# A change to a kernel

A Trainium2 kernel in raw Bass. Each change is traced through the code before it is run; then its result is given, and at the end why.

## The inputs

The reference program's inputs, by name, type and shape:

~~~text
L0_attn_x: float32 [8, 256, 128]
L0_attn_W_in: float32 [552, 128]
L0_attn_W_dt: float32 [256, 8]
L0_attn_b_dt: float32 [256]
L0_attn_A_log: float32 [256, 16]
L0_attn_D: float32 [256]
L0_attn_conv_w: float32 [256, 1, 4]
L0_attn_conv_b: float32 [256]
L0_attn_W_out: float32 [128, 256]
L0_attn_ln_g: float32 [128]
L0_attn_ln_b: float32 [128]
L0_ffn_Wq: float32 [128, 128]
L0_ffn_routers: float32 [255, 128]
L0_ffn_leaf_keys: float32 [256, 128]
L0_ffn_leaf_values: float32 [256, 128]
L0_ffn_Wout_w: float32 [128, 128]
L0_ffn_Wout_b: float32 [128]
L1_attn_Wq: float32 [4, 128, 128]
L1_attn_Wk: float32 [4, 128, 128]
L1_attn_Wv: float32 [4, 128, 128]
L1_attn_Wg: float32 [4, 128, 128]
L1_attn_Wo: float32 [4, 128, 128]
L1_attn_W1: float32 [4, 128, 256]
L1_attn_W2: float32 [4, 256, 128]
L1_attn_ln_scale: float32 [128]
L1_attn_ln_bias: float32 [128]
L1_attn_gn_scale: float32 [4, 128]
L1_attn_gn_bias: float32 [4, 128]
L1_ffn_Wg: float32 [128, 8]
L1_ffn_bg: float32 [8]
L1_ffn_W1: float32 [8, 128, 128]
L1_ffn_b1: float32 [8, 128]
L1_ffn_W2: float32 [8, 128, 128]
L1_ffn_b2: float32 [8, 128]
~~~

## The kernel

This version passes the check below. Parts that the changes do not touch are left out, as marked.

~~~python
from contextlib import ExitStack
import numpy as np
import concourse.bass as bass
from concourse import mybir
F32 = mybir.dt.float32
BF16 = mybir.dt.bfloat16
ALU = mybir.AluOpType
ACT = mybir.ActivationFunctionType
AX = mybir.AxisListType.X
P = 128
D = 128
B, S = 8, 256
T = B * S // P
G = 4
GT = T // G
GC = GT * P
EPS = 1e-5
NSTATE = 16
STATE_PAIRS = NSTATE // 2
ROUNDS = 4 * STATE_PAIRS
HALVES = 2
TAPS = 4
RANK = 8
DEPTH = 8
LEAVES = 1 << DEPTH
LOW_LEVELS = 5
LAYERS = 4
HEADS, DH = 8, 16
CHUNK = 64
CHUNKS = GC // CHUNK
SEQ_CHUNKS = S // CHUNK
PARITY, PAIR = 2, 4
EXPERTS = 8
def offsets(*parts):
    at, out = 0, {}
    for name, width in parts:
        out[name] = slice(at, at + width)
        at += width
    return out, at
WA, WA_W = offsets(("x", 256), ("z", 256), ("bc", 32), ("dtin", P), ("dtw", 256), ("tap", TAPS * 256),
                   ("out", 256), ("conv_b", 2), ("b_dt", 2), ("alog", 2 * NSTATE), ("dskip", 2),
                   ("ln_g", D), ("ln_b", D))
WB, WB_W = offsets(("q", D), ("routers", LEAVES), ("values", LEAVES), ("wout", D), ("bias", D))
WD, WD_W = offsets(("w1", EXPERTS * D), ("w2", EXPERTS * D), ("b1", EXPERTS), ("gate", EXPERTS),
                   ("bg", EXPERTS), ("b2", D))
WL, WL_W = offsets(("qk", 4 * P), ("v", P), ("g", P), ("wo", P), ("gn", 2 * P), ("w1", 2 * P), ("w2", 2 * P))
CS, CS_W = offsets(("ident", P), ("causal", CHUNK), ("same_head", P), ("parity", PARITY), ("pair", 2),
# ... lines 48 to 73 left out
def selectors():
    sel = np.zeros((P, 2 * NSTATE, P), np.float32)
    for s in range(2 * NSTATE):
        for part in range(3):
            sel[s + 32 * part, s] = 1.0
    return sel.reshape(P, -1)
class Steps:
    def __init__(self, eng, sem):
        self.eng, self.sem, self.n = eng, sem, 0
    def put(self, ins):
        ins.then_inc(self.sem, 1)
        self.n += 1
    def settle(self):
        self.eng.wait_ge(self.sem, self.n)
class Counter:
    def __init__(self):
        self.n = 0
    def next(self):
        self.n += 1
        return self.n
class PerGroup:
    def __init__(self, sem, per, primed):
        self.sem, self.per, self.primed = sem, per, primed
    def at(self, layer, g, k=None):
        turn, ahead = layer
        count = (turn + ahead + self.primed) * self.per * G + self.per * g + (self.per if k is None else k)
        assert count > 0
        return self.sem, count
class Results:
    def __init__(self, sems):
        self.sems = sems
    def at(self, layer, g, k):
        return self.sems[g], k
SCHEDULE = (
    (0.192, "stats1", 0), (0.399, "norm1", 0), (0.533, "turn1", 0), (0.816, "rotate", 0), (1.087, "spread", 0),
    (1.142, "spread", 1), (1.309, "keys", 0), (1.296, "scores", 0), (1.515, "values", 0), (1.012, "gate", 0),
    (1.516, "scores", 1), (1.562, "states", 0), (1.957, "mix", 0), (2.010, "gather", 0), (2.068, "heads", 0),
    (2.295, "square", 0), (2.509, "var", 0), (2.835, "unit", 0), (3.161, "out_turn", 0), (3.276, "scale", 0),
    (3.447, "out", 0), (3.507, "stats2", 0), (3.532, "norm2", 0), (3.912, "ffn_turn", 0), (4.053, "ffn_up", 0),
    (4.152, "ffn_down", 0),)
def layer_order():
    placed = sorted(((g + t) % G, g + t, what, k, g) for g in range(G) for t, what, k in SCHEDULE)
    return [(what, k, g, int(at < G)) for _, at, what, k, g in placed]
LAYER = layer_order()
TREE_SCHEDULE = (
# ... lines 119 to 121 left out
FIRST_STEPS_AT, FIRST_STEPS_SCALE = 13.25, 1.00
TREE_STEPS = {what for _, what in TREE_SCHEDULE}
OPENING = [(what, k, g, 0) for _, what, k, g in sorted(
    [(g + t, what, 0, g) for g in range(G) for t, what in TREE_SCHEDULE]
    + [(FIRST_STEPS_AT + FIRST_STEPS_SCALE * (g + t), what, k, g) for g in range(G) for t, what, k in SCHEDULE if g + t < G])]
POWERS = [(what, g) for what, _, g, _ in OPENING
           if what in ("t1", "g_stats", "b_stats", "t2_stats", "rx_stats", "stats1", "stats2", "var")]
POWER_OF = {(norm, g): G + 1 + POWERS.index((what, g)) for g in range(G) for what, norm in (
    ("g_stats", "o_norm"), ("b_stats", "b_norm"), ("t2_stats", "t2_norm"), ("rx_stats", "rx_norm"))}
EXPERT_SCHEDULE = (
# ... lines 132 to 137 left out
LAST_TAILS = [(g + t, what, k, g) for g in range(G) for t, what, k in SCHEDULE if g + t >= G]
ENDING = [(what, k, g, 0) for _, what, k, g in sorted(
    LAST_TAILS + [(g + t, what, k, g) for g in range(G) for t, what, k in EXPERT_SCHEDULE])]
EXPERT_STEPS = {what for _, what, _ in EXPERT_SCHEDULE}
HIDDEN = [(g, k) for what, k, g, _ in ENDING if what == "hidden"]
RESULTS = [(g, k) for what, k, g, _ in ENDING if what == "expert"]
HIDDEN_SLOTS = 4
TURNED = [t for t in range(ROUNDS) if t % 2 == 1]
FLIP_AHEAD = 6
def fill_order():
    fills = []
    for q in range(2 * ROUNDS):
        turn, h = divmod(q, 2)
        g, place = divmod(turn + FLIP_AHEAD // 2, STATE_PAIRS)
        if h == 0 and place == 0 and 0 < g < G:
            fills.append(("flip", g, 0))
        fills.append(("turned" if turn in TURNED else "rows", turn, h))
        if q == 1:
            fills.append(("flip", 0, 0))
    return fills
FILL_ORDER = fill_order()
FILL_OF = {(turn, h): n for n, (what, turn, h) in enumerate(FILL_ORDER) if what != "flip"}
FLIP_OF = {g: n for n, (what, g, _) in enumerate(FILL_ORDER) if what == "flip"}
ROWS_BEFORE = [sum(t not in TURNED for t in range(turn)) for turn in range(ROUNDS + 1)]
def four_blocks(nc, x, wa, wb, wl, wd, lnc, const, sel, out):
    with ExitStack() as ctx:
        def sbuf(name, width, dtype=F32):
            return ctx.enter_context(nc.sbuf_tensor(name, [P, width], dtype))
        def sem(name):
            return ctx.enter_context(nc.semaphore(name))
        X = sbuf("X", T * D)
        Wa, Wb, Wl, Wd = sbuf("Wa", WA_W), sbuf("Wb", WB_W), sbuf("Wl", WL_W), sbuf("Wd", WD_W)
        Cs = sbuf("Cs", CS_W)
# ... lines 171 to 179 left out
        ident = Cs[:, CS["ident"]]
        st3, mv3 = st[:].rearrange("p (t s) -> p t s", s=6), mv[:].rearrange("p (t s) -> p t s", s=2)
        X3 = X[:].rearrange("p (t d) -> p t d", d=D)
        psum = ctx.enter_context(nc.psum_tensor("psum", [P, 8 * GC], F32))
        bank = [psum[:, i * GC:(i + 1) * GC] for i in range(8)]
        ARENA = 37400
        arena = sbuf("arena", ARENA)
        top = [0]
        def take(width):
            top[0] += width
            assert top[0] <= ARENA, top[0]
            return arena[:, top[0] - width:top[0]]
        Xn = take(T * D)
        T1 = take(T * D)
        Z = take(HALVES * 2048).rearrange("p (h c) -> p h c", h=HALVES)
# ... lines 195 to 197 left out
        U = take(HALVES * 2048).rearrange("p (h c) -> p h c", h=HALVES)
# ... lines 199 to 224 left out
        Bn3, T23 = Bn.rearrange("p (t d) -> p t d", d=D), T2.rearrange("p (t d) -> p t d", d=D)
        top[0] = 0
        R, Hn, Ht = take(T * D), take(T * D), take(T * D)
        Kt = take(4 * (SEQ_CHUNKS - 1) * P).rearrange("p (b n) -> p b n", b=4)
        States = take(4 * (SEQ_CHUNKS - 1) * P).rearrange("p (b n) -> p b n", b=4)
        Th, Yt, Gyt = take(2 * GC), take(2 * GC), take(2 * GC)
        Ft = take(2 * 2 * GC)
# ... lines 232 to 236 left out
        Ka = take(2 * CHUNKS * P).rearrange("p (c n) -> p c n", n=P)
        Qr = take(2 * GC)
        Tc = take(2 * GT * 2 * D).rearrange("p (t a d) -> p t a d", t=2 * GT, a=2)
        Ts = take(2 * GT * 2 * D).rearrange("p (t a d) -> p t a d", t=2 * GT, a=2)
        Va = take(2 * CHUNKS * P).rearrange("p (c n) -> p c n", n=P)
# ... lines 242 to 273 left out
        lp_turned, lp_rows, b_proj, t2_ready, t2_normed, xb_ready = (
            sem("lp_turned"), sem("lp_rows"), sem("b_proj"), sem("t2_ready"), sem("t2_normed"), sem("xb_ready"))
        def per_group(name, per=1, primed=0):
            return PerGroup(sem(name), per, primed)
        r_new, vd_zero, r_normed, xc_ready = sem("r_new"), sem("vd_zero"), sem("r_normed"), sem("xc_ready")
        r_new_in = PerGroup(r_new, 1, 0)
        r_newer = PerGroup(r_new, 1, 1)
        c_normed, c_turned, hn_rows = per_group("c_normed"), per_group("c_turned"), per_group("hn_rows", 1, 1)
        proj, rotated, summed = per_group("proj", 2), per_group("rotated", 4), per_group("summed", 2)
        v_done, v_ready = per_group("v_done"), per_group("v_ready", 1, 1)
        g_done, th_ready, sg_ready = per_group("g_done"), per_group("th_ready"), per_group("sg_ready", 1, 1)
        k_spread, q_spread = per_group("k_spread"), per_group("q_spread")
        kq_turned = per_group("kq_turned", 2, 1)
        k_turned, k_tokens = per_group("k_turned", 2), per_group("k_tokens", 2, 1)
        scores, masked = per_group("scores", 4), per_group("masked", 4, 1)
        state_done, states = per_group("state_done", 2), per_group("states", 2, 1)
        added, yt_rows, y_turned = per_group("added", 1, 1), per_group("yt_rows", 1, 1), per_group("y_turned")
        centred, squared, y_unit = per_group("centred", 1, 1), per_group("squared"), per_group("y_unit")
        gy_turned, gy_affine, gy_rows = per_group("gy_turned"), per_group("gy_affine", 1, 1), per_group("gy_rows")
        wo_done, r_mid = per_group("wo_done"), per_group("r_mid", 1, 1)
        f_normed, f_turned, f_rows = per_group("f_normed"), per_group("f_turned"), per_group("f_rows", 1, 1)
        w1_done, gelu_ready, w2_done = per_group("w1_done", 2), per_group("gelu_ready", 2, 1), per_group("w2_done")
        primed = (hn_rows, kq_turned, v_ready, sg_ready, k_tokens, masked, states, added, yt_rows, centred,
                  gy_affine, r_mid, f_rows, gelu_ready)
        FILLS = {
            "turn1": ((0, hn_rows, 1),), "heads": ((0, centred, 1),), "out_turn": ((0, gy_affine, 1),),
            "ffn_turn": ((0, f_rows, 1),),
            "rotate": ((4, rotated, 2), (1, rotated, 4)), "spread": ((5, k_spread, 1), (4, q_spread, 1)),
            "values": ((1, v_ready, 1),), "gate": ((1, sg_ready, 1),),
            "keys": ((7, k_tokens, 1), (5, k_tokens, 2)), "states": ((5, states, 1), (7, states, 2)),
            "mix": ((6, yt_rows, 1),), "out": ((4, r_mid, 1),), "ffn_up": ((4, gelu_ready, 1), (7, gelu_ready, 2)), "ffn_down": ((7, r_newer, 1),)}
        d_normed, d_turned, d_rows, logits_done, shifted, exps, chosen, oh_turned, oh_rows = (
            per_group("d_normed"), per_group("d_turned"), per_group("d_rows"), per_group("expert_logits"),
# ... lines 307 to 311 left out
        def group(g):
            return slice(g * GC, (g + 1) * GC)
        def tile(t):
            return slice(t * P, (t + 1) * P)
        def split_levels(eng, own, tiles, low, high):
            for level in range(low, high):
                n = 1 << level
                now, then = (LpA, LpB) if level % 2 else (LpB, LpA)
                right, left = then[:, tiles, 1:2 * n:2], then[:, tiles, 0:2 * n:2]
                own.put(eng.tensor_tensor(right, now[:, tiles, 0:n], Gates[:, tiles, n - 1:2 * n - 1], ALU.mult))
                own.settle()
                ins = eng.tensor_tensor(left, now[:, tiles, 0:n], right, ALU.subtract)
                if level < high - 1:
                    own.put(ins)
                    own.settle()
            return ins
        c_dram = nc.dram_tensor("c_rows_by_state", (NSTATE, T * P), F32).ap()
# ... lines 329 to 380 left out
        def _(pool):
            own = Steps(pool, pol)
            norms = Counter()
            def rstd(g):
                pool.wait_ge(var_ready, norms.next())
                own.put(pool.tensor_tensor(ve[:, g * GT:(g + 1) * GT], mv3[:, g * GT:(g + 1) * GT, 1], eps[:, 0:GT], ALU.add))
                own.settle()
                pool.tensor_tensor(rs[:, g * GT:(g + 1) * GT], ve[:, g * GT:(g + 1) * GT], mhalf[:, 0:GT],
                                   ALU.pow).then_inc(rstd_ready, 1)
            def rstd_and_shift(g):
                tiles = slice(g * GT, (g + 1) * GT)
                pool.wait_ge(var_ready, norms.next())
                own.put(pool.tensor_tensor(ve[:, tiles], mv3[:, tiles, 1], eps[:, 0:GT], ALU.add))
                own.put(pool.tensor_tensor(shift[:, tiles], zeros[:, 0:GT], mv3[:, tiles, 0], ALU.subtract))
                own.settle()
                own.put(pool.tensor_tensor(rs[:, tiles], ve[:, tiles], mhalf[:, 0:GT], ALU.pow))
                own.settle()
                pool.tensor_tensor(shift[:, tiles], shift[:, tiles], rs[:, tiles], ALU.mult).then_inc(rstd_ready, 1)
# ... lines 399 to 441 left out
            def tree_step(what, g):
# ... lines 443 to 459 left out
                if what == "o_norm":
                    pool.wait_ge(o_normed, g + 1)
                    pool.tensor_tensor(xg, xg, T13[:, g * GT:(g + 1) * GT, :], ALU.add).then_inc(xa_ready, 1)
                if what == "t2_norm":
                    pool.wait_ge(t2_normed, g + 1)
                    pool.tensor_tensor(xg, xg, T23[:, g * GT:(g + 1) * GT, :], ALU.add).then_inc(xb_ready, 1)
            def layer_steps(order, turn):
                for what, part, g, ahead in order:
# ... lines 468 to 471 left out
                    if what == "spread":
# ... lines 473 to 476 left out
                        for e in range(2):
                            ins = pool.tensor_tensor(to[:, :, :, e], to[:, :, :, e], other[:, :, :, 1 - e], ALU.add)
                            if e == 0:
                                own.put(ins)
                        ins.then_inc(summed.sem, 1)
                    if what == "var":
                        cols = slice(g * 96 + 64, g * 96 + 96)
                        pool.wait_ge(var_ready, norms.next())
                        pool.tensor_tensor(gst[:, cols], gst[:, cols], mhalf[:], ALU.pow).then_inc(rstd_ready, 1)
            for step in OPENING:
                if step[0] in TREE_STEPS:
# ... lines 488 to 492 left out
            for step in ENDING:
# ... lines 494 to 499 left out
                if what == "r_norm":
                    pool.wait_ge(r_normed, g + 1)
                    pool.tensor_tensor(xg, xg, Hn3[:, g * GT:(g + 1) * GT, :], ALU.add).then_inc(xc_ready, 1)
                if what == "t_norm":
                    pool.wait_ge(t3_normed, g + 1)
                    pool.tensor_tensor(xg, xg, T33[:, g * GT:(g + 1) * GT, :], ALU.add).then_inc(xd_ready, 1)
        @block.scalar
        def _(act):
            own = Steps(act, act_steps)
            act.wait_ge(pads, 2)
            def input_rows(g):
                act.wait_ge(a_turned, g + 1)
                act.copy(Xt3[:, 2 * g:2 * g + 2, TAPS - 1:], bank[g % 2].rearrange("p (b s) -> p b s", b=2)).then_inc(a_rows, 1)
# ... lines 513 to 554 left out
            def decays(turn, h):
                g, pair = divmod(turn, STATE_PAIRS)
                act.wait_ge(scanned, turn * 2 + h + 1)
                seq = "p (b s) -> p b s"
                for e in range(2):
                    ins = act.activation(
                        Da[:, h, group(e)].rearrange(seq, s=S)[:, :, 1:],
                        Dt[:, h, group(g)].rearrange(seq, s=S)[:, :, 1:], ACT.Exp,
                        scale=Aneg[:, 2 * pair + e + h * NSTATE:2 * pair + e + h * NSTATE + 1])
                ins.then_inc(da_ready, 1)
            def keep_flip(g):
                act.wait_ge(flipped, g + 1)
                if g == 0:
                    act.wait_ge(c_out, 16 * G)
                act.copy(Flip[g % 2], row_buffer[FLIP_OF[g] % 3]).then_inc(flip_ready, 1)
            def token_products(n, part):
                g, pair = divmod(TURNED[n], STATE_PAIRS)
                if n >= 2:
                    act.wait_ge(b_rows, 2 * TURNED[n - 2] + 2)
                act.wait_ge(flip_ready, g + 1)
                act.wait_ge(bt_ready, 1)
                for k in range(GT):
                    column = (g * GT + k) * 2 * NSTATE + 2 * pair + part
                    ins = act.activation(Wslot[n % 2][:, part, k, :], Flip[g % 2][:, k * 256:(k + 1) * 256], ACT.Identity,
                                         scale=Bt_rows[:, column:column + 1])
                ins.then_inc(w_ready, 1)
# ... lines 581 to 591 left out
            def normalise(dst3, src3, what, g, done):
                act.wait_ge(rstd_ready, POWER_OF[what, g])
                for t in range(g * GT, (g + 1) * GT):
                    ins = act.activation(dst3[:, t, :], src3[:, t, :], ACT.Identity, bias=shift[:, t:t + 1], scale=rs[:, t:t + 1])
                ins.then_inc(done, 1)
            def tree_step(what, g):
# ... lines 598 to 605 left out
                if what == "b_turn":
                    act.wait_ge(b_turned, g + 1)
                    act.copy(Bt[:, group(g)], bank[g % 2]).then_inc(b_rows_t, 1)
                if what == "logits":
                    for t in range(2 * g, 2 * g + 2):
                        act.wait_ge(logits, t + 1)
                        act.activation(Gates[:, 2 * t:2 * t + 2, :], bank[2 + t % 2], ACT.Sigmoid).then_inc(gated, 1)
                if what == "lp":
                    for h in range(2):
                        act.wait_ge(lp_turned, 2 * g + h + 1)
                        act.copy(LpT[:, g, h, :], bank[4 + h]).then_inc(lp_rows, 1)
            act.wait_ge(lnc_in, 16)
            act.wait_ge(const_in, 16)
            def layer_steps(order, turn):
                for what, part, g, ahead in order:
# ... lines 621 to 623 left out
                    if what == "turn1":
                        act.wait_ge(*c_turned.at(layer, g))
                        act.activation(Ht[:, group(g)], bank[0], ACT.Identity, bias=Lnc[:, 1:2],
                                       scale=Lnc[:, 0:1]).then_inc(hn_rows.sem, 1)
                    if what == "values":
                        act.wait_ge(vd_zero, 1)
                        act.wait_ge(*v_done.at(layer, g))
                        act.wait_ge(*added.at(layer, g - 2))
                        for a in range(PARITY):
                            half_rows = slice(CHUNK * a, CHUNK * a + CHUNK)
                            dst = Va[half_rows, chunks, :].rearrange("p c (j w) -> p (c j) w", j=PAIR)[:, :, DH * a:DH * a + DH]
                            ins = act.copy(dst, bank[FILLS[what][0][0]][half_rows, :].rearrange("p (c i) -> p c i", i=DH))
                            if a == 0:
                                own.put(ins)
                        ins.then_inc(v_ready.sem, 1)
                    if what == "gate":
                        act.wait_ge(*g_done.at(layer, g))
                        act.activation(Th[:, half], bank[FILLS[what][0][0]], ACT.Tanh, scale=0.5).then_inc(th_ready.sem, 1)
                    if what == "spread":
                        copies, masks, done = ((Ka, "parity", k_spread), (Qp, "pair", q_spread))[part]
                        act.wait_ge(*kq_turned.at(layer, g, part + 1))
                        act.wait_ge(*added.at(layer, g - 2))
                        rows = bank[FILLS[what][part][0]]
                        for i in range(2):
# ... lines 648 to 652 left out
                        if part == 1:
                            ins = act.copy(Qr[:, half], rows)
                        ins.then_inc(done.sem, 1)
                    if what == "keys":
                        for b in range(2):
                            act.wait_ge(*k_turned.at(layer, g, b + 1))
                            act.copy(Kt[:, g % 2 * 2 + b, :], bank[FILLS[what][b][0]][:, 0:(SEQ_CHUNKS - 1) * P]).then_inc(k_tokens.sem, 1)
                    if what == "gather":
                        act.wait_ge(*added.at(layer, g))
                        act.copy(Yt[:, half], bank[FILLS["mix"][0][0]]).then_inc(yt_rows.sem, 1)
                    if what == "square":
                        act.wait_ge(*centred.at(layer, g))
                        act.square(Ys, Yc[:, group(g)]).then_inc(squared.sem, 1)
                    if what == "out_turn":
                        act.wait_ge(*gy_turned.at(layer, g))
                        if g == 0:
                            act.wait_ge(gn_in, turn * 32 + 32 * (ahead + 1))
                        act.activation(Gyt[:, half], bank[0], ACT.Identity, bias=Gn[:, 1:2], scale=Gn[:, 0:1]).then_inc(gy_affine.sem, 1)
                    if what == "ffn_turn":
                        act.wait_ge(*f_turned.at(layer, g))
# ... lines 673 to 714 left out
        def _(dve):
# ... lines 716 to 718 left out
            def stats(src3, g):
                tiles = range(g * GT, (g + 1) * GT)
                for t in tiles:
                    own.put(dve.bn_stats(st3[:, t, :], src3[:, t, :]))
                own.settle()
                own.put(dve.memset(scratch[:, 0:1], 0.0))
                for t in tiles:
                    ins = dve.bn_aggr(mv3[:, t, :], st3[:, t, :])
                    if t < tiles[-1]:
                        own.put(ins)
                ins.then_inc(var_ready, 1)
                due[g] = norms.next()
            def normalise(dst3, src3, g, done):
                dve.wait_ge(rstd_ready, due.pop(g))
                tiles = range(g * GT, (g + 1) * GT)
                for t in tiles:
                    ins = dve.tensor_scalar(dst3[:, t, :], src3[:, t, :], mv3[:, t, 0:1], rs[:, t:t + 1], ALU.subtract, ALU.mult)
                    if t < tiles[-1]:
                        own.put(ins)
                ins.then_inc(done, 1)
# ... lines 739 to 787 left out
            def gate_rows(g, h):
                dve.wait_ge(hc_used, 2 * STATE_PAIRS * (g + 1) + h + 1)
                zz = Z[:, h, group(g)]
                dve.tensor_tensor(zz, bank[h], zz, ALU.mult).then_inc(y_gated, 1)
            def rows_of(turn, h):
                return row_buffer[FILL_OF[turn, h] % 3]
            def input_products(turn):
                g = turn // STATE_PAIRS
                for h in range(HALVES):
                    dve.wait_ge(b_rows, turn * 2 + h + 1)
                    rows = rows_of(turn, h).rearrange("p (e c) -> p e c", e=2)
                    dtu = Dtu[:, h, group(g)].unsqueeze(1).broadcast_to((P, 2, GC))
                    dve.tensor_tensor(rows, dtu, rows, ALU.mult).then_inc(b_used, 1)
# ... lines 801 to 817 left out
            def tree_step(what, g):
# ... lines 819 to 848 left out
                if what == "b_proj":
                    dve.wait_ge(b_proj, g + 1)
                    bias = Wb[:, WB["bias"]].unsqueeze(1).broadcast_to((P, GT, D))
                    dve.tensor_tensor(T23[:, tiles, :], bank[6 + g % 2].rearrange("p (t d) -> p t d", d=D),
                                      bias, ALU.add).then_inc(t2_ready, 1)
                if what == "t2_stats":
                    dve.wait_ge(t2_ready, g + 1)
# ... lines 856 to 865 left out
            def layer_steps(order, turn):
                for what, part, g, ahead in order:
# ... lines 868 to 874 left out
                        normalise(Hn3, R3, g, c_normed.sem)
                    if what == "rotate":
                        dve.wait_ge(*kq_turned.at(layer, g - 2))
                        for b in range(2):
                            dve.wait_ge(*proj.at(layer, g, b + 1))
                            tiles = slice(g % 2 * GT + 2 * b, g % 2 * GT + 2 * b + 2)
                            for dst, table in ((Tc, "turn_cos"), (Ts, "turn_sin")):
                                dve.tensor_tensor(dst[:, tiles].rearrange("p t a d -> p (t a d)"), bank[FILLS[what][b][0]],
                                                  Cs[:, CS[table]], ALU.mult).then_inc(rotated.sem, 1)
                    if what == "gate":
                        dve.wait_ge(*th_ready.at(layer, g))
                        dve.scalar_tensor_tensor(Sg[:, group(g)], Th[:, half], 1.0, bank[FILLS[what][0][0]], ALU.add, ALU.mult).then_inc(sg_ready.sem, 1)
                    if what == "scores":
                        by_query = "p (c j q) -> p c j q"
                        mask = Cs[:, CS["causal"]].unsqueeze(1).unsqueeze(1).broadcast_to((P, SEQ_CHUNKS, 2, CHUNK))
                        for t in range(2):
                            dve.wait_ge(*scores.at(layer, g, 2 * part + t + 1))
                            if part == t == 0:
                                dve.wait_ge(*added.at(layer, g - 1))
                            att = Att[:, SEQ_CHUNKS * part:SEQ_CHUNKS * (part + 1), 2 * CHUNK * t:2 * CHUNK * (t + 1)]
                            dve.tensor_tensor(att.rearrange("p c (j q) -> p c j q", q=CHUNK),
                                              bank[2 + t].rearrange(by_query, j=2, q=CHUNK), mask, ALU.mult).then_inc(masked.sem, 1)
                    if what == "states":
                        for b in range(2):
                            dve.wait_ge(*state_done.at(layer, g, b + 1))
                            if b == 0:
                                dve.wait_ge(*added.at(layer, g - 2))
                            width = (SEQ_CHUNKS - 1) * P
                            own_block = Cs[:, CS["same_head"]].unsqueeze(1).broadcast_to((P, SEQ_CHUNKS - 1, P))
                            dve.tensor_tensor(States[:, g % 2 * 2 + b, :].rearrange("p (c f) -> p c f", f=P),
                                              bank[FILLS[what][b][0]][:, 0:width].rearrange("p (c f) -> p c f", f=P),
                                              own_block, ALU.mult).then_inc(states.sem, 1)
                    if what == "heads":
                        dve.wait_ge(*y_turned.at(layer, g))
                        own.put(dve.tensor_reduce(sums, bank[0].rearrange(as3, i=DH), AX, ALU.add))
# ... lines 910 to 912 left out
                        dve.tensor_tensor(Yc[:, group(g)].rearrange(as3, i=DH), bank[0].rearrange(as3, i=DH),
                                          mean.unsqueeze(2).broadcast_to((P, 32, DH)), ALU.subtract).then_inc(centred.sem, 1)
                    if what == "var":
                        dve.wait_ge(*squared.at(layer, g))
                        own.put(dve.tensor_reduce(var, Ys.rearrange(as3, i=DH), AX, ALU.add))
                        own.settle()
                        dve.tensor_scalar(var, var, 1.0 / DH, EPS, ALU.mult, ALU.add).then_inc(var_ready, 1)
                        due["heads", g] = norms.next()
                    if what == "unit":
                        dve.wait_ge(rstd_ready, due.pop(("heads", g)))
                        y = Yc[:, group(g)].rearrange(as3, i=DH)
                        dve.tensor_tensor(y, y, var.unsqueeze(2).broadcast_to((P, 32, DH)), ALU.mult).then_inc(y_unit.sem, 1)
                    if what == "scale":
                        dve.wait_ge(*gy_affine.at(layer, g))
                        dve.wait_ge(*sg_ready.at(layer, g))
                        dve.tensor_tensor(Gyt[:, half], Gyt[:, half], Sg[:, group(g)], ALU.mult).then_inc(gy_rows.sem, 1)
                    if what == "out":
                        dve.wait_ge(*wo_done.at(layer, g))
                        dve.scalar_tensor_tensor(R[:, group(g)], bank[FILLS[what][0][0]], 0.5, R[:, group(g)], ALU.mult, ALU.add).then_inc(r_mid.sem, 1)
                    if what == "stats2":
                        dve.wait_ge(*r_mid.at(layer, g))
# ... lines 934 to 950 left out
            def step_of(ins):
                own.put(ins)
                own.settle()
            def spread(v):
                return v.unsqueeze(2).broadcast_to((P, GT, EXPERTS))
# ... lines 956 to 1009 left out
        def _(pe):
            def turn_tiles(dst, src3, g):
                for k in range(GT):
                    ins = pe.transpose(dst[:, tile(k)], src3[:, g * GT + k, :], ident)
                return ins
            def tokens(dst, rows, weights, width=D):
                for k in range(GT):
                    for i, (r, w) in enumerate(zip(rows, weights)):
                        ins = pe.matmul(dst[:, k * width:(k + 1) * width], r[:, tile(k)], w, start=i == 0,
                                        stop=i == len(rows) - 1)
                return ins
# ... lines 1021 to 1025 left out
            def turn_input(g):
                pe.wait_ge(a_normed, g + 1)
                if g >= 2:
                    pe.wait_ge(bc_rest, g - 1)
                turn_tiles(bank[g % 2], Xn3, g).then_inc(a_turned, 1)
# ... lines 1031 to 1063 left out
                ins = pe.matmul(bank[7][:, 256 + h * P:256 + (h + 1) * P], Wb[:, WB["values"]][:, tile(h)], Wb[:, WB["wout"]],
                                start=True, stop=True)
# ... lines 1066 to 1098 left out
            def skip_row(g, h):
                if g:
                    pe.wait_ge(y_gated, HALVES * (g - 1) + h + 1)
                pe.matmul(bank[h], DiagD[:, tile(h)], U[:, h, group(g)], start=True, stop=False, skip_group_check=True)
            def add_states(turn, h):
                pe.wait_ge(hc_ready, turn * 2 + (h + 5))
                for e in range(2):
                    ins = pe.matmul(bank[h], ident, Hc[:, h, group(e)], start=False, stop=False, skip_group_check=True)
                ins.then_inc(hc_used, 1)
# ... lines 1108 to 1162 left out
            def claim(what, i, layer, g):
                b, reader, k = FILLS[what][i]
                for event, of, at_group, nth in held.get(b, ()):
                    pe.wait_ge(*event.at(of, at_group, nth))
                held[b] = [(reader, layer, g, k)]
                return bank[b]
            def layer_steps(order, turn):
                for what, part, g, ahead in order:
# ... lines 1171 to 1173 left out
                    if what == "turn1":
                        pe.wait_ge(*c_normed.at(layer, g))
                        turn_tiles(claim(what, 0, layer, g), Hn3, g).then_inc(c_turned.sem, 1)
                    if what == "rotate":
                        pe.wait_ge(*hn_rows.at(layer, g))
                        if g == 0:
                            pe.wait_ge(qkvg_in, turn * 16 + 16 * (ahead + 1))
# ... lines 1181 to 1187 left out
                    if what == "spread":
                        pe.wait_ge(*summed.at(layer, g, part + 1))
                        dst = claim(what, part, layer, g)
                        for t in range(GT):
                            ins = pe.transpose(dst[:, tile(t)], Tc[:, g % 2 * GT + t, part, :], ident)
                        ins.then_inc(kq_turned.sem, 1)
                    if what == "values":
                        dst = claim(what, 0, layer, g)
                        for c in range(CHUNKS):
                            for a in range(PARITY):
                                cols = slice(g * GC + c * CHUNK, g * GC + (c + 1) * CHUNK)
                                ins = pe.matmul(dst[a * CHUNK:(a + 1) * CHUNK, c * CHUNK:(c + 1) * CHUNK], Ht[:, cols],
                                                Wl[:, WL["v"]][:, a * (D // 2):(a + 1) * (D // 2)], start=True, stop=True)
                        ins.then_inc(v_done.sem, 1)
                    if what == "gate":
                        pe.matmul(claim(what, 0, layer, g), Wl[:, WL["g"]], Ht[:, group(g)], start=True, stop=True).then_inc(g_done.sem, 1)
                    if what == "keys":
                        pe.wait_ge(*k_spread.at(layer, g))
                        for b in range(2):
                            dst = claim(what, b, layer, g)
                            for c in range(SEQ_CHUNKS - 1):
                                ins = pe.transpose(dst[:, tile(c)], Ka[:, chunk0 + b * SEQ_CHUNKS + c, :], ident)
                            ins.then_inc(k_turned.sem, 1)
                    if what == "scores":
                        if part == 0:
                            pe.wait_ge(*q_spread.at(layer, g))
                        pe.wait_ge(*masked.at(layer, g, 2 * part))
                        for c in range(SEQ_CHUNKS):
                            i = chunk0 + SEQ_CHUNKS * part + c
                            for t in range(2):
                                rows = slice(64 * t, 64 * (t + 1))
                                ins = pe.matmul(bank[2 + t][:, tile(c)], Ka[rows, i, :], Qp[rows, i, :], start=True, stop=True)
                                if c == SEQ_CHUNKS - 1:
                                    ins.then_inc(scores.sem, 1)
                    if what == "states":
                        pe.wait_ge(*v_ready.at(layer, g))
                        for b in range(2):
                            pe.wait_ge(*k_tokens.at(layer, g, b + 1))
                            dst = claim(what, b, layer, g)
                            for c in range(SEQ_CHUNKS - 1):
                                ins = pe.matmul(dst[:, tile(c)], Kt[:, seq0 + b, tile(c)], Va[:, chunk0 + b * SEQ_CHUNKS + c, :],
                                                start=True, stop=True)
                            ins.then_inc(state_done.sem, 1)
                    if what == "mix":
                        rows_y = claim(what, 0, layer, g)
                        for b in range(2):
                            y = rows_y[:, b * S:(b + 1) * S]
                            pe.wait_ge(*states.at(layer, g, b + 1))
                            for c in range(SEQ_CHUNKS - 1):
                                later = slice((c + 1) * CHUNK, S)
                                pe.matmul(y[:, later], States[:, seq0 + b, tile(c)], Qr[:, half][:, b * S:(b + 1) * S][:, later],
                                          start=b == c == 0, stop=False, skip_group_check=True)
                            pe.wait_ge(*masked.at(layer, g, 2 * b + 2))
                            for c in range(SEQ_CHUNKS):
                                for j in range(PAIR):
                                    rows = slice(2 * DH * j, 2 * DH * (j + 1))
                                    ins = pe.matmul(y[rows, c * CHUNK:(c + 1) * CHUNK], Va[:, chunk0 + b * SEQ_CHUNKS + c, rows],
                                                    Att[:, b * SEQ_CHUNKS + c, j * CHUNK:(j + 1) * CHUNK], start=False,
                                                    stop=True, skip_group_check=True)
                        ins.then_inc(added.sem, 1)
                    if what == "heads":
                        pe.wait_ge(*yt_rows.at(layer, g))
                        dst = claim(what, 0, layer, g)
                        for k in range(GT):
                            ins = pe.transpose(dst[:, tile(k)], Yt[:, half][:, tile(k)], ident)
                        ins.then_inc(y_turned.sem, 1)
                    if what == "out_turn":
                        pe.wait_ge(*y_unit.at(layer, g))
                        turn_tiles(claim(what, 0, layer, g), Yc.rearrange("p (t d) -> p t d", d=D), g).then_inc(gy_turned.sem, 1)
                    if what == "out":
                        pe.wait_ge(*gy_rows.at(layer, g))
                        if g == 0:
                            pe.wait_ge(out_in, turn * 16 + 16 * (ahead + 1))
                        tokens(claim(what, 0, layer, g), [Gyt[:, half]], [Wl[:, WL["wo"]]]).then_inc(wo_done.sem, 1)
                    if what == "ffn_turn":
                        pe.wait_ge(*f_normed.at(layer, g))
# ... lines 1264 to 1298 left out
                    tokens(claim(what, 0, one, g), [Dtr[:, group(g)]], [Wd[:, WD["gate"]]], EXPERTS).then_inc(logits_done.sem, 1)
# ... lines 1300 to 1328 left out
def _pack(width, where, parts):
    out = np.zeros((P, width), np.float32)
    for name, a in parts.items():
        a = a.reshape(a.shape[0], -1)
        out[: a.shape[0], where[name].start : where[name].start + a.shape[1]] = a
    return out
def _columns(v):
    return np.ascontiguousarray(v.reshape(-1, P).T)
def _everywhere(v):
    return np.broadcast_to(v.reshape(1, -1), (P, v.size))
def _rotated(w):
    return np.concatenate([w, w.reshape(D, D // 2, 2)[..., ::-1].reshape(D, D)], 1)
def kernel(**inputs):
# ... lines 1342 to 1370 left out
    for name, v in arrays.items():
        arrays[name] = v = np.ascontiguousarray(v)
        named[name] = nc.dram_tensor(name, v.shape, mybir.dt.from_np(v.dtype), kind="ExternalInput").ap()
    out = nc.dram_tensor("out", (B, S, D), F32, kind="ExternalOutput").ap()
# ... lines 1375 to 1378 left out
~~~

## The check

Each version is built for the chip and then run in the instruction-level simulator with its race detector on. The run must end, and the outputs must be finite and agree with the reference within bounds. A version can fail by a data race, a semaphore race, a deadlock, NaN or inf, wrong values, a read of memory that it has not written, or a refusal by the build. The simulator fills memory that was never written with NaN and refuses most reads of bytes that still belong to an earlier tile.

## Change 1, to the kernel above

~~~diff
--- before.py
+++ after.py
@@ -106,7 +106,7 @@
         return self.sems[g], k
 SCHEDULE = (
     (0.192, "stats1", 0), (0.399, "norm1", 0), (0.533, "turn1", 0), (0.816, "rotate", 0), (1.087, "spread", 0),
-    (1.142, "spread", 1), (1.309, "keys", 0), (1.296, "scores", 0), (1.515, "values", 0), (1.012, "gate", 0),
+    (1.142, "spread", 1), (1.296, "scores", 0), (1.515, "values", 0), (1.012, "gate", 0),
     (1.516, "scores", 1), (1.562, "states", 0), (1.957, "mix", 0), (2.010, "gather", 0), (2.068, "heads", 0),
     (2.295, "square", 0), (2.509, "var", 0), (2.835, "unit", 0), (3.161, "out_turn", 0), (3.276, "scale", 0),
     (3.447, "out", 0), (3.507, "stats2", 0), (3.532, "norm2", 0), (3.912, "ffn_turn", 0), (4.053, "ffn_up", 0),
@@ -225,7 +225,7 @@
         Bn3, T23 = Bn.rearrange("p (t d) -> p t d", d=D), T2.rearrange("p (t d) -> p t d", d=D)
         top[0] = 0
         R, Hn, Ht = take(T * D), take(T * D), take(T * D)
-        Kt = take(4 * (SEQ_CHUNKS - 1) * P).rearrange("p (b n) -> p b n", b=4)
+        Vt = take(2 * GT * P).rearrange("p (t n) -> p t n", n=P)
         States = take(4 * (SEQ_CHUNKS - 1) * P).rearrange("p (b n) -> p b n", b=4)
         Th, Yt, Gyt = take(2 * GC), take(2 * GC), take(2 * GC)
         Ft = take(2 * 2 * GC)
@@ -284,7 +284,7 @@
         g_done, th_ready, sg_ready = per_group("g_done"), per_group("th_ready"), per_group("sg_ready", 1, 1)
         k_spread, q_spread = per_group("k_spread"), per_group("q_spread")
         kq_turned = per_group("kq_turned", 2, 1)
-        k_turned, k_tokens = per_group("k_turned", 2), per_group("k_tokens", 2, 1)
+        prefixed = per_group("prefixed")
         scores, masked = per_group("scores", 4), per_group("masked", 4, 1)
         state_done, states = per_group("state_done", 2), per_group("states", 2, 1)
         added, yt_rows, y_turned = per_group("added", 1, 1), per_group("yt_rows", 1, 1), per_group("y_turned")
@@ -293,14 +293,14 @@
         wo_done, r_mid = per_group("wo_done"), per_group("r_mid", 1, 1)
         f_normed, f_turned, f_rows = per_group("f_normed"), per_group("f_turned"), per_group("f_rows", 1, 1)
         w1_done, gelu_ready, w2_done = per_group("w1_done", 2), per_group("gelu_ready", 2, 1), per_group("w2_done")
-        primed = (hn_rows, kq_turned, v_ready, sg_ready, k_tokens, masked, states, added, yt_rows, centred,
+        primed = (hn_rows, kq_turned, v_ready, sg_ready, masked, states, added, yt_rows, centred,
                   gy_affine, r_mid, f_rows, gelu_ready)
         FILLS = {
             "turn1": ((0, hn_rows, 1),), "heads": ((0, centred, 1),), "out_turn": ((0, gy_affine, 1),),
             "ffn_turn": ((0, f_rows, 1),),
             "rotate": ((4, rotated, 2), (1, rotated, 4)), "spread": ((5, k_spread, 1), (4, q_spread, 1)),
             "values": ((1, v_ready, 1),), "gate": ((1, sg_ready, 1),),
-            "keys": ((7, k_tokens, 1), (5, k_tokens, 2)), "states": ((5, states, 1), (7, states, 2)),
+            "states": ((5, states, 1), (7, states, 2)),
             "mix": ((6, yt_rows, 1),), "out": ((4, r_mid, 1),), "ffn_up": ((4, gelu_ready, 1), (7, gelu_ready, 2)), "ffn_down": ((7, r_newer, 1),)}
         d_normed, d_turned, d_rows, logits_done, shifted, exps, chosen, oh_turned, oh_rows = (
             per_group("d_normed"), per_group("d_turned"), per_group("d_rows"), per_group("expert_logits"),
@@ -479,6 +479,12 @@
                             if e == 0:
                                 own.put(ins)
                         ins.then_inc(summed.sem, 1)
+                    if what == "states":
+                        pool.wait_ge(*states.at(layer, g))
+                        sums = States[:, g % 2 * 2:g % 2 * 2 + 2, :].rearrange("p s (c f) -> p s c f", f=P)
+                        own.put(pool.tensor_tensor(sums[:, :, 1, :], sums[:, :, 1, :], sums[:, :, 0, :], ALU.add))
+                        own.settle()
+                        pool.tensor_tensor(sums[:, :, 2, :], sums[:, :, 2, :], sums[:, :, 1, :], ALU.add).then_inc(prefixed.sem, 1)
                     if what == "var":
                         cols = slice(g * 96 + 64, g * 96 + 96)
                         pool.wait_ge(var_ready, norms.next())
@@ -629,12 +635,17 @@
                         act.wait_ge(vd_zero, 1)
                         act.wait_ge(*v_done.at(layer, g))
                         act.wait_ge(*added.at(layer, g - 2))
-                        for a in range(PARITY):
-                            half_rows = slice(CHUNK * a, CHUNK * a + CHUNK)
-                            dst = Va[half_rows, chunks, :].rearrange("p c (j w) -> p (c j) w", j=PAIR)[:, :, DH * a:DH * a + DH]
-                            ins = act.copy(dst, bank[FILLS[what][0][0]][half_rows, :].rearrange("p (c i) -> p c i", i=DH))
-                            if a == 0:
-                                own.put(ins)
+                        tiles = slice(g % 2 * GT, (g % 2 + 1) * GT)
+                        rows = bank[FILLS[what][0][0]]
+                        own.put(act.copy(Vt[:, tiles, :].rearrange("p t n -> p (t n)"), rows))
+                        for e in range(2):
+                            from_rows = rows[CHUNK * e:CHUNK * e + CHUNK, :].rearrange("p (t j a i) -> p t j a i", t=GT, j=PAIR, a=PARITY)
+                            for a in range(PARITY):
+                                to_rows = Va[CHUNK * a:CHUNK * a + CHUNK, chunks, :].rearrange(
+                                    "p (t e) (j a i) -> p t e j a i", e=2, j=PAIR, a=PARITY)
+                                ins = act.copy(to_rows[:, :, e, :, a, :], from_rows[:, :, :, a, :])
+                                if e * PARITY + a < 3:
+                                    own.put(ins)
                         ins.then_inc(v_ready.sem, 1)
                     if what == "gate":
                         act.wait_ge(*g_done.at(layer, g))
@@ -653,10 +664,6 @@
                         if part == 1:
                             ins = act.copy(Qr[:, half], rows)
                         ins.then_inc(done.sem, 1)
-                    if what == "keys":
-                        for b in range(2):
-                            act.wait_ge(*k_turned.at(layer, g, b + 1))
-                            act.copy(Kt[:, g % 2 * 2 + b, :], bank[FILLS[what][b][0]][:, 0:(SEQ_CHUNKS - 1) * P]).then_inc(k_tokens.sem, 1)
                     if what == "gather":
                         act.wait_ge(*added.at(layer, g))
                         act.copy(Yt[:, half], bank[FILLS["mix"][0][0]]).then_inc(yt_rows.sem, 1)
@@ -875,6 +882,7 @@
                         normalise(Hn3, R3, g, c_normed.sem)
                     if what == "rotate":
                         dve.wait_ge(*kq_turned.at(layer, g - 2))
+                        dve.wait_ge(*states.at(layer, g - 2))
                         for b in range(2):
                             dve.wait_ge(*proj.at(layer, g, b + 1))
                             tiles = slice(g % 2 * GT + 2 * b, g % 2 * GT + 2 * b + 2)
@@ -899,11 +907,13 @@
                             dve.wait_ge(*state_done.at(layer, g, b + 1))
                             if b == 0:
                                 dve.wait_ge(*added.at(layer, g - 2))
-                            width = (SEQ_CHUNKS - 1) * P
-                            own_block = Cs[:, CS["same_head"]].unsqueeze(1).broadcast_to((P, SEQ_CHUNKS - 1, P))
-                            dve.tensor_tensor(States[:, g % 2 * 2 + b, :].rearrange("p (c f) -> p c f", f=P),
-                                              bank[FILLS[what][b][0]][:, 0:width].rearrange("p (c f) -> p c f", f=P),
-                                              own_block, ALU.mult).then_inc(states.sem, 1)
+                            chunks = slice(b, SEQ_CHUNKS - 1, 2)
+                            count = (2, 1)[b]
+                            own_block = Cs[:, CS["same_head"]].unsqueeze(1).unsqueeze(1).broadcast_to((P, 2, count, P))
+                            dve.tensor_tensor(
+                                States[:, g % 2 * 2:g % 2 * 2 + 2, :].rearrange("p s (c f) -> p s c f", f=P)[:, :, chunks, :],
+                                bank[FILLS[what][b][0]][:, 0:2 * count * P].rearrange("p (s c f) -> p s c f", s=2, f=P),
+                                own_block, ALU.mult).then_inc(states.sem, 1)
                     if what == "heads":
                         dve.wait_ge(*y_turned.at(layer, g))
                         own.put(dve.tensor_reduce(sums, bank[0].rearrange(as3, i=DH), AX, ALU.add))
@@ -1193,23 +1203,16 @@
                         ins.then_inc(kq_turned.sem, 1)
                     if what == "values":
                         dst = claim(what, 0, layer, g)
-                        for c in range(CHUNKS):
-                            for a in range(PARITY):
-                                cols = slice(g * GC + c * CHUNK, g * GC + (c + 1) * CHUNK)
-                                ins = pe.matmul(dst[a * CHUNK:(a + 1) * CHUNK, c * CHUNK:(c + 1) * CHUNK], Ht[:, cols],
-                                                Wl[:, WL["v"]][:, a * (D // 2):(a + 1) * (D // 2)], start=True, stop=True)
+                        in_order = Wl[:, WL["v"]].rearrange("p (a j i) -> p j a i", a=PARITY, j=PAIR)
+                        for t in range(GT):
+                            ins = pe.matmul(dst[:, tile(t)].rearrange("p (j a i) -> p j a i", j=PAIR, a=PARITY),
+                                            Ht[:, group(g)][:, tile(t)], in_order, start=True, stop=True)
                         ins.then_inc(v_done.sem, 1)
                     if what == "gate":
                         pe.matmul(claim(what, 0, layer, g), Wl[:, WL["g"]], Ht[:, group(g)], start=True, stop=True).then_inc(g_done.sem, 1)
-                    if what == "keys":
-                        pe.wait_ge(*k_spread.at(layer, g))
-                        for b in range(2):
-                            dst = claim(what, b, layer, g)
-                            for c in range(SEQ_CHUNKS - 1):
-                                ins = pe.transpose(dst[:, tile(c)], Ka[:, chunk0 + b * SEQ_CHUNKS + c, :], ident)
-                            ins.then_inc(k_turned.sem, 1)
                     if what == "scores":
                         if part == 0:
+                            pe.wait_ge(*k_spread.at(layer, g))
                             pe.wait_ge(*q_spread.at(layer, g))
                         pe.wait_ge(*masked.at(layer, g, 2 * part))
                         for c in range(SEQ_CHUNKS):
@@ -1221,21 +1224,24 @@
                                     ins.then_inc(scores.sem, 1)
                     if what == "states":
                         pe.wait_ge(*v_ready.at(layer, g))
+                        pe.wait_ge(*summed.at(layer, g, 1))
+                        dsts = [claim(what, a, layer, g) for a in range(2)]
                         for b in range(2):
-                            pe.wait_ge(*k_tokens.at(layer, g, b + 1))
-                            dst = claim(what, b, layer, g)
-                            for c in range(SEQ_CHUNKS - 1):
-                                ins = pe.matmul(dst[:, tile(c)], Kt[:, seq0 + b, tile(c)], Va[:, chunk0 + b * SEQ_CHUNKS + c, :],
-                                                start=True, stop=True)
-                            ins.then_inc(state_done.sem, 1)
+                            for c, a, at in sorted(((0, 0, 2 * b), (1, 1, b), (2, 0, 2 * b + 1)), key=lambda x: b * x[1]):
+                                rows = slice(CHUNK * a, CHUNK * (a + 1))
+                                t = g % 2 * GT + 2 * b + c // 2
+                                ins = pe.matmul(dsts[a][:, tile(at)], Tc[rows, t, 0, :], Vt[rows, t, :], start=True, stop=True)
+                                if b == 1 and c > 0:
+                                    ins.then_inc(state_done.sem, 1)
                     if what == "mix":
                         rows_y = claim(what, 0, layer, g)
                         for b in range(2):
                             y = rows_y[:, b * S:(b + 1) * S]
-                            pe.wait_ge(*states.at(layer, g, b + 1))
+                            if b == 0:
+                                pe.wait_ge(*prefixed.at(layer, g))
                             for c in range(SEQ_CHUNKS - 1):
-                                later = slice((c + 1) * CHUNK, S)
-                                pe.matmul(y[:, later], States[:, seq0 + b, tile(c)], Qr[:, half][:, b * S:(b + 1) * S][:, later],
+                                following = slice((c + 1) * CHUNK, (c + 2) * CHUNK)
+                                pe.matmul(y[:, following], States[:, seq0 + b, tile(c)], Qr[:, half][:, b * S:(b + 1) * S][:, following],
                                           start=b == c == 0, stop=False, skip_group_check=True)
                             pe.wait_ge(*masked.at(layer, g, 2 * b + 2))
                             for c in range(SEQ_CHUNKS):
~~~

### Trace

1. The hunks in order.
   - `SCHEDULE` drops `keys`.
   - The arena swaps `Kt` (4*3*128 = 1536 columns) for `Vt` (2*4*128 = 1024).
   - `k_turned` and `k_tokens` go, with `k_tokens` also leaving `primed`. `prefixed` comes in, and the `keys` entry leaves `FILLS`.
   - Pool gains a `states` step that updates `States` in place.
   - ACT `values` writes `Vt`, then `Va` with four copies. ACT `keys` goes.
   - DVE `rotate` gains a wait on `states`. DVE `states` rearranges banks 5 and 7 into `States`.
   - PE `values` writes bank 1 per 128-token tile, and PE `keys` goes. `scores` gains the `k_spread` wait.
   - PE `states` reads `Tc` and `Vt` into banks 5 and 7. `mix` waits on `prefixed` and applies each state to one chunk only.

2. Values. GT = 4 and P = 128. `in_order` turns the weight columns `(a j i)` with a=2, j=4, i=16 into order `j a i`, which has three free dims with steps 16, 64, 1. Each output is 128 tokens by 128 columns at `tile(t)` of bank 1, so it fits one bank. Every matmul has `start=True` and nothing accumulates, so clearing the bits of earlier tiles leaves their data intact. The output order `(j a i)` matches the column order of `Va`.

3. ACT copies. For e=0, a=1 the source is partitions 0-63 of bank 1 and the target is `Va[64:128]`, chunks 2t, columns (j, a=1, i). For e=1, a=0 the source is partitions 64-127 and the target partitions 0-63, chunks 2t+1. Tile t half e is chunk 2t+e, so the tokens agree, and each half of `Va` receives only heads of its own parity, as before. Does the shift of partitions break an operand rule? Each side takes its own start partition from dim 0 and stays inside its tensor, and both starts are quadrant boundaries. Free dims are t, j, i: three. `own.put` covers e*2+a = 0, 1, 2, and the fourth copy raises `v_ready`. ScalarE is strict FIFO, so that event stands behind the earlier four instructions. The `claim` on bank 1 waits for the same event, which also covers the `Vt` copy.

4. `Vt` reuse. Group g writes slot g%2 after `added.at(layer, g - 2)`. PE reads `Vt` for g-2 in `states`, before the `mix` that raises `added`. By the Trainium skill's TensorE page, MATMULs complete in program order, so the reuse is closed. The reader of `Vt` waits on `v_ready`.

5. Removed key path. Who now orders `Ka` before `scores`? The added `pe.wait_ge(*k_spread.at(layer, g))` at part 0 does. ACT reuses `Ka` after `added` of g-2, which follows those scores. The printed lines keep no use of `Kt`, `k_turned` or `k_tokens`.

6. PE `states`. For b=0 the sort key is 0 throughout, giving (c0, a0, at0), (c1, a1, at0), (c2, a0, at1). For b=1 the order is (c0, at2), (c2, at3) in bank 5, then (c1, at1) in bank 7. The first `state_done` therefore comes after all four tiles of bank 5, the second after both tiles of bank 7: two increments, equal to `per`. The tile index is 2b + c//2 and the rows are 64a, so chunk 1 is the upper half of tile 2b and chunk 2 the lower half of tile 2b+1: correct.

7. Do row tiles collide? K=64 at rows 0 and K=64 at rows 64 are different row tiles, and the Trainium skill's PSUM page forbids such writes into one bank at once. a=0 goes only to bank 5 and a=1 only to bank 7. DVE reads bank 5 while PE may write bank 7, which are separate banks.

8. Operand `Tc`. Pool finishes the key part with `summed` k=1, and PE waits on `summed.at(layer, g, 1)`. For reuse, DVE `rotate` of g waits on `states.at(layer, g - 2)`. With turn 0, g=0 the count is 8-4+2 = 6, within the 8 primed. With g=2 it is 8+2 = 10, reached only after both DVE reads of group 0, hence after every PE read of `Tc` there. For g=0 of the next layer the count is 14, group 2 of the layer before, scheduled at 3.562 against rotate at 4.816. DVE's wait on its own semaphore is thus always for an earlier step.

9. DVE `states`. b=0: `slice(0, 3, 2)` picks chunks 0, 2, with bank 5 read as s=2, c=2, 512 columns. b=1: `slice(1, 3, 2)` picks chunk 1, with bank 7 read as 2*1*128 = 256 columns. The mask broadcasts to (P,2,count,P). At most three free dims arise, and only one input is in PSUM. All three chunks of both sequences are written.

10. Pool prefix. It waits for both increments (count 10 for g=0, turn 0), adds chunk 0 to 1, settles, then adds 1 to 2. All operands are SBUF. `own.settle()` orders the dependent second add. DVE overwrites the slot only after `added.at(g - 2)`, which follows PE's `prefixed` wait, so both Pool writes are covered too.

11. Mix. Chunk c+1 gets prefix c, equal to the old sum over earlier states. b=c=0 starts on columns 64:128 and clears the bank's bits. Columns 128:192, 192:256 and sequence 1's find clear bits and overwrite, and chunk 0 columns are first written by the attention product, also overwriting. Later products accumulate. `prefixed` covers b=1 as well.

12. Does any wait close a cycle? At one group the chain is values 1.515, PE states 1.562, DVE, Pool, mix 1.957. PE claims both banks at 1.562: bank 5 was last used by `spread` 0, bank 7 by `ffn_up` or `ffn_down` at fractions .053 and .152, both earlier than .562. `prefixed` counts (turn+ahead)*4+g+1, one increment per group. No cycle shows.

13. Arithmetic of the key scale. `States` formerly used `Ka`, copied with the `parity` column, and now uses raw `Tc`. If `parity` held anything but 0 and 1 the result would change. The constant's fill is left out, so no guess is made. With plain masks, summing the two parities gives exactly the unmasked product.

14. Arena. All buffers after `Vt` move down 512 columns, `States` to 7168. These alias earlier-phase buffers such as `Z` (4096 to 8192), and the neighbouring allocations and their guards are partly left out. Total use falls, so the space assertion holds. The printed lines show no new overlap in time.

15. Weighing. The riskiest new access is PE's late read of `Tc` against the next rotate, closed by `dve.wait_ge(*states.at(layer, g - 2))`. Next comes the two-row-tile write, closed by the bank split on `a`. The remaining doubt is the unseen key scale and the shifted aliases. The forecast is that the version passes.

Verdict before the run: it passes the check (chance of passing: 82 in 100).

### Result

The version passed the check.

## Why change 1 passed

A near version failed with a data race:

~~~text
PsumBankConflict: PSUM bank conflict (core 0): DVE READ(psum) and the earlier PE WRITE(psum) both use PSUM bank 5, partitions 0-31, and nothing orders them: the earlier instruction is PE instruction #751 and engine DVE is only synchronized with PE instructions through #750.
Prior Instruction I-6014 :  PE Matmult out=[dt.float32@psum_set+2944:[[4096, 128], [1, 128]]] in=[dt.float32@arena_set+6528:[[37400, 64], [1, 128]], dt.float32@arena_set+26752:[[37400, 64], [1, 128]]] start_tensor_calc=True stop_tensor_calc=True tile_size=(64, 128) tile_position=(0, 0)  update:S[state_done]++1
[cut]
~~~

From that version to this one:

~~~diff
--- before.py
+++ after.py
@@ -1228,5 +1228,5 @@
                         dsts = [claim(what, a, layer, g) for a in range(2)]
                         for b in range(2):
-                            for c, a, at in ((0, 0, 2 * b), (1, 1, b), (2, 0, 2 * b + 1)):
+                            for c, a, at in sorted(((0, 0, 2 * b), (1, 1, b), (2, 0, 2 * b + 1)), key=lambda x: b * x[1]):
                                 rows = slice(CHUNK * a, CHUNK * (a + 1))
                                 t = g % 2 * GT + 2 * b + c // 2
~~~

The easiest place to break was the completion event of PE `states`. Both banks are filled across both sequences, and the increment sits at `if b == 1 and c > 0`. DVE takes the first `state_done` as leave to read bank 5, and the second for bank 7.

With `key=lambda x: b * x[1]`, the b=1 order is (0, 0, 2), (2, 0, 3), (1, 1, 1). The first increment rides on the last bank 5 tile and the second on the last bank 7 tile.

The near version kept c in order 0, 1, 2. Its first increment came after bank 7's tile, and bank 5's tile 3 was still to come, carrying the second. The message fits: the prior write is at offset 2944 = 5*512 + 3*128, has `tile_position=(0, 0)` and updates `state_done`. DVE was synchronized only through #750, one short of #751.

The deciding rule comes from the message and from the Trainium skill's PSUM page: two engines on one bank and quadrant need an ordering. The TensorE page adds that MATMULs complete in program order, so an increment on a MATMUL covers the MATMULs issued before it.

The row tiles stay apart because `dsts[a]` sends a=0 only to bank 5 and a=1 only to bank 7. `dve.wait_ge(*states.at(layer, g - 2))` guards the later reuse of `Tc`. Chip behaviour: not run.

The trace in hindsight. The forecast was right. Step 6 decided it: it ran the sort for b=0 and b=1 and found the first `state_done` after all four tiles of bank 5, the second after both of bank 7. Recomputed from the code, the counts 6, 10 and 14, the 512-column shift and `States` at 7168 all hold. One sentence of step 13 is false as written: summing the two parities gave only the entries whose key and value heads have the same parity, not the whole unmasked product. The two agree only after DVE multiplies by `same_head`, which both versions do, so the forecast stands.

Step 13 left the `parity` fill open, and step 14 the aliases in left-out lines. The result settles both for the simulated inputs, since values agreed and no race or stale read was reported. Step 14's sentence that the printed lines show no new overlap rested partly on unseen allocations.

To carry over. When one loop fills two PSUM banks and its increments release them one at a time, list the matmuls in issue order and check that each increment follows the last write to the bank its reader takes.
